# First full version of the fused adjacency-biased attention layer with residual layernorm: hand-synchronised projections with DRAM spill, SBUF-resident edge bias, per-head attention pipeline

A Trainium2 kernel in raw Bass, reviewed for correctness before it was run.

## The reference

~~~python
import numpy as np
import jax
import jax.numpy as jnp
def _softmax(x, axis=-1):
    return jax.nn.softmax(x, axis=axis)
def _gelu(x):
    return jax.nn.gelu(x, approximate=True)
def _silu(x):
    return jax.nn.silu(x)
def _sigmoid(x):
    return jax.nn.sigmoid(x)
def _layernorm(x, axis=-1, eps=1e-05):
    m = jnp.mean(x, axis=axis, keepdims=True)
    v = jnp.var(x, axis=axis, keepdims=True)
    return (x - m) / jnp.sqrt(v + eps)
def _scatter_add(tgt, idx, src, axis=0):
    return tgt.at[idx].add(src)
def _segment_sum(src, seg, n):
    return jax.ops.segment_sum(src, seg, n)
kernel_name = 'mk_adj_resnorm_d1_adj_r2_7b90ea'
def setup_inputs(seed: int=0):
    np.random.seed(seed)
    _w = jnp.asarray
    def _rec_inputs():
        import jax
        import jax.numpy as jnp
        _gk = jax.random.key(seed)
        x = -0.000929 + 1 * jax.random.normal(jax.random.fold_in(_gk, 1), (1354, 256), jnp.float32)
        _w = (1.0 + jnp.arange(1354, dtype=jnp.float32)) ** (-0.5)
        _w = _w / _w.mean()
        _pij = jnp.clip(0.0118168 * _w[:, None] * _w[None, :], 0.0, 1.0)
        _a = jax.random.uniform(jax.random.fold_in(_gk, 2), (1354, 1354)) < _pij
        _af = _a.astype(jnp.float32)
        _af = _af * jax.random.uniform(jax.random.fold_in(_gk, 3), (1354, 1354), jnp.float32, 0.05, 5.22011)
        adj = _af
        return (x, adj)
    x, adj = _rec_inputs()
    def _L0_gnn_setup():
        import jax, jax.numpy as jnp
        import numpy as np
        N = 1024
        HID = 256
        H = 8
        key = jax.random.key(seed)
        ks = jax.random.split(key, 8)
        x = jax.random.normal(ks[0], (N, HID), dtype=jnp.float32)
        sp = jax.random.normal(ks[1], (N, N), dtype=jnp.float32)
        zero_mask = jax.random.uniform(ks[2], (N, N)) < 0.2
        spatial_encoding = jnp.where(zero_mask, 0.0, sp)
        edge_encoding = jax.random.normal(ks[3], (N, N), dtype=jnp.float32)
        s = 1.0 / np.sqrt(HID)
        Wq = jax.random.normal(ks[4], (HID, HID * H), dtype=jnp.float32) * s
        Wk = jax.random.normal(ks[5], (HID, HID * H), dtype=jnp.float32) * s
        Wv = jax.random.normal(ks[6], (HID, HID * H), dtype=jnp.float32) * s
        Wout = jax.random.normal(ks[7], (HID * H, HID), dtype=jnp.float32) * (1.0 / np.sqrt(HID * H))
        return {'x': x, 'spatial_encoding': spatial_encoding, 'edge_encoding': edge_encoding, 'Wq': Wq, 'Wk': Wk, 'Wv': Wv, 'Wout': Wout}
    _L0_gnn_all = _L0_gnn_setup()
    _L0_gnn_in = {k: v for k, v in _L0_gnn_all.items() if k in ('Wq', 'Wk', 'Wv', 'Wout')}
    del _L0_gnn_all
    return {'x': x, 'adj': adj, 'L0_gnn_Wq': _L0_gnn_in['Wq'], 'L0_gnn_Wk': _L0_gnn_in['Wk'], 'L0_gnn_Wv': _L0_gnn_in['Wv'], 'L0_gnn_Wout': _L0_gnn_in['Wout']}
def reference(x, adj, L0_gnn_Wq, L0_gnn_Wk, L0_gnn_Wv, L0_gnn_Wout):
    import jax
    import jax.numpy as jnp
    def _L0_gnn_ref(x, spatial_encoding, edge_encoding, Wq, Wk, Wv, Wout):
        import jax, jax.numpy as jnp
        import numpy as np
        N = 1024
        HID = 256
        H = 8
        n, d = x.shape
        h = Wq.shape[1] // d
        scale = d ** (-0.5)
        q = (x @ Wq).reshape(h, n, d)
        k = (x @ Wk).reshape(h, n, d)
        v = (x @ Wv).reshape(h, n, d)
        a = jnp.einsum('hnd,hmd->hnm', q, k) * scale
        a = a + spatial_encoding + edge_encoding
        mask = spatial_encoding == 0.0
        a = jnp.where(mask, -1000000.0, a)
        a = jax.nn.softmax(a, axis=-1)
        a = jnp.where(mask, 0.0, a)
        out = jnp.einsum('hnm,hmd->hnd', a, v)
        out = out.transpose(1, 0, 2).reshape(n, h * d)
        return out @ Wout
    x = _layernorm(x + _L0_gnn_ref(x, adj, adj, L0_gnn_Wq, L0_gnn_Wk, L0_gnn_Wv, L0_gnn_Wout), axis=-1)
    return x
_drawn_inputs = setup_inputs
def setup_inputs(seed=0):
    import zlib
    import numpy as np
    out = dict(_drawn_inputs(seed))
    spreads = {}
    factors = {}
    for name, (base, spread) in spreads.items():
        noise = np.random.default_rng([zlib.crc32(name.encode()), seed]).standard_normal(out[name].shape)
        drawn = base * np.exp(spread * noise) if base else spread * noise
        out[name] = jnp.asarray(drawn.astype(out[name].dtype))
    for name, factor in factors.items():
        out[name] = (out[name] * factor).astype(out[name].dtype)
    return out
~~~

## The kernel

A first version; none has passed the check yet.

The kernel computes all eight heads of masked attention over 1354 nodes, folds each head's slice of Wout into V, adds the result to x and layernorms it on one core with explicit semaphores. Phase one turns x, projects K, Q and V·Wout per head through three two-bank PSUM sets, and spills them to DRAM. Phase two keeps the transformed adjacency resident in SBUF and runs a software pipeline of scores, bias and row minimum, exp, transpose, PV and accumulate over eleven row tiles per head. Float32r hi/lo splits with three matmul terms keep the products close to fp32.

~~~python
import concourse.bass as bass
from concourse import mybir
from contextlib import ExitStack
FP32 = mybir.dt.float32
F32R = mybir.dt.float32r
ACT = mybir.ActivationFunctionType
ALU = mybir.AluOpType
N = 1354
D = 256
H = 8
P = 128
C = H
DC = D // P
TILES = -(-N // P)
NP = TILES * P
LAST = N - (TILES - 1) * P
WIN = N // C + 1
HALF = 4
NODES_HALF = HALF * N // C
PAD = 8
W1 = PAD + NP
BANK = 512
SETS = 3
GROUPS = 15
USES = GROUPS // SETS
TERMS = ((0, 0), (0, 1), (1, 0))
MASKED = 1e30
FLOOR = 1e6
NOFLOOR = 3e38
EPS = 1e-5
def program(nc, x, adj, wq, wk, wv, wout, y):
    kscr = nc.dram_tensor("k_spill", (H, P, DC, N), FP32, kind="Internal").ap()
    qscr = nc.dram_tensor("q_spill", (H, P, DC, NP), FP32, kind="Internal").ap()
    vscr = nc.dram_tensor("v_spill", (H, P, TILES * D), FP32, kind="Internal").ap()
    base = -(-nc.sbuf_base // 32) * 32
    class Region:
        at = base
        def __init__(self, size):
            size = -(-size // 32) * 32
            self.start, self.end = Region.at, Region.at + size
            Region.at = self.end
            self.next = self.start
        def put(self, name, shape, dt):
            size = 4
            for s in shape[1:]:
                size *= s
            size = -(-size // 32) * 32
            assert self.next + size <= self.end, name
            t = nc.alloc_sbuf_tensor_at(name, shape, dt, offset=self.next)
            self.next += size
            return t
        def again(self):
            self.next = self.start
            return self
    keep = Region(TILES * D * 4 + P * 4 + 1280)
    acc = keep.put("acc", [P, TILES, D], FP32)
    ident = keep.put("ident", [P, P], FP32)
    nmin = keep.put("nmin", [P, 2], FP32)
    dsum = keep.put("dsum", [P, 2], FP32)
    eabs = keep.put("eabs", [P, 2], FP32)
    den = keep.put("den", [P, 2], FP32)
    rden = keep.put("rden", [P, 2], FP32)
    nabs = keep.put("nabs", [P, TILES], FP32)
    floor = keep.put("floor", [P, TILES], FP32)
    minus_floor = keep.put("minus_floor", [P, 1], FP32)
    eps = keep.put("eps", [P, 1], FP32)
    stats = keep.put("stats", [P, TILES, 6], FP32)
    mv = keep.put("mv", [P, TILES, 2], FP32)
    std = keep.put("std", [P, TILES], FP32)
    rstd = keep.put("rstd", [P, TILES], FP32)
    r = Region(4 * DC * C * D * 4)
    wk2 = [r.put(f"wk_{s}", [P, DC, C * D], F32R) for s in ("hi", "lo")]
    wq2 = [r.put(f"wq_{s}", [P, DC, C * D], F32R) for s in ("hi", "lo")]
    edge = r.again().put("edge", [P, TILES, N], FP32)
    r = Region(2 * DC * C * D * 4)
    wv2 = [r.put(f"wv_{s}", [P, DC, C * D], F32R) for s in ("hi", "lo")]
    r.again()
    k2 = [r.put(f"k_{s}", [P, DC, N], F32R) for s in ("hi", "lo")]
    q2 = [[r.put(f"q_{s}{b}", [P, DC, P], F32R) for s in ("hi", "lo")] for b in range(2)]
    r = Region(2 * DC * W1 * 4)
    vt2 = [r.put(f"vt_{s}", [P, DC, W1], F32R) for s in ("hi", "lo")]
    r.again()
    pt2 = [[r.put(f"pt_{s}{b}", [P, NP], F32R) for s in ("hi", "lo")] for b in range(2)]
    r = Region(2 * TILES * D * 4)
    xt2 = [r.put(f"xt_{s}", [P, DC, N], F32R) for s in ("hi", "lo")]
    r.again()
    v2 = [r.put(f"v_{s}", [P, TILES * D], F32R) for s in ("hi", "lo")]
    r = Region(4 * W1 * 4)
    kq_out = [r.put(f"kq_out{i}", [P, W1], FP32) for i in range(4)]
    r.again()
    prob = [r.put(f"prob{b}", [P, NP], FP32) for b in range(2)]
    qraw = r.put("qraw", [P, DC, NP], FP32)
    r = Region(2 * TILES * D * 4)
    land = [r.put(f"land{b}", [P, C * D], FP32) for b in range(2)]
    vp_out = r.again().put("vp_out", [P, TILES * D], FP32)
    vraw = r.again().put("vraw", [P, TILES * D], FP32)
    kraw = r.put("kraw", [P, DC, N], FP32)
    r = Region(3 * DC * D * 4)
    wo_raw = r.put("wo_raw", [P, DC, D], FP32)
    wo2 = [r.put(f"wo_{s}", [P, DC, D], F32R) for s in ("hi", "lo")]
    absent = r.again().put("absent", [P, N], FP32)
    with ExitStack() as ctx:
        ps = ctx.enter_context(nc.psum_tensor("ps", [P, 8 * BANK], FP32))
        sets = [ps[:, 2 * s * BANK:2 * (s + 1) * BANK].rearrange("p (c n) -> p c n", c=4) for s in range(SETS)]
        score = ps[:, 0:N]
        ptp = ps[:, 3 * BANK:3 * BANK + NP]
        pv = [ps[:, (6 + b) * BANK:(6 + b) * BANK + D] for b in range(2)]
        xtp = [ps[:, 0:N], ps[:, 3 * BANK:3 * BANK + N]]
        def sem(name):
            return ctx.enter_context(nc.semaphore(name))
        x_clear, x_loaded, ident_made, x_turned = sem("x_clear"), sem("x_loaded"), sem("ident_made"), sem("x_turned")
        xt_hi, xt_ready = sem("xt_hi"), sem("xt_ready")
        w_loaded = [sem(f"w_loaded{b}") for b in range(2)]
        wk_hi, wk_ready, w_hi, w_ready = sem("wk_hi"), sem("wk_ready"), sem("w_hi"), sem("w_ready")
        pads_clear = sem("pads_clear")
        wo_loaded, wo_hi, wo_ready = sem("wo_loaded"), sem("wo_hi"), sem("wo_ready")
        set_full = [sem(f"set_full{s}") for s in range(SETS)]
        set_free = [sem(f"set_free{s}") for s in range(SETS)]
        vt_hi = sem("vt_hi")
        kq_spilled = [sem(f"kq_spilled{i}") for i in range(4)]
        vp_spilled = sem("vp_spilled")
        adj_loaded = [sem(f"adj_loaded{b}") for b in range(3)]
        edge_clear, absent_known, edge_ready = sem("edge_clear"), sem("absent_known"), sem("edge_ready")
        no_absent, floor_ready = sem("no_absent"), sem("floor_ready")
        prob_clear, consts = sem("prob_clear"), sem("consts")
        k_loaded, q_loaded, v_loaded = sem("k_loaded"), sem("q_loaded"), sem("v_loaded")
        k_hi, k_ready, v_hi, v_ready = sem("k_hi"), sem("k_ready"), sem("v_hi"), sem("v_ready")
        q_hi, q_ready = sem("q_hi"), sem("q_ready")
        scored, biased, exped, guarded = sem("scored"), sem("biased"), sem("exped"), sem("guarded")
        turned, pt_hi, pt_ready = sem("turned"), sem("pt_hi"), sem("pt_ready")
        summed, rden_ready, pv_done, added = sem("summed"), sem("rden_ready"), sem("pv_done"), sem("added")
        stat_done, mean_done, std_done, rstd_done, normed, stored = (
            sem("stat_done"), sem("mean_done"), sem("std_done"), sem("rstd_done"), sem("normed"), sem("stored"))
        def use(g, head):
            return head * USES + g // SETS
        def window(t, h4):
            return t[:, bass.ds(PAD - 2 * h4, WIN * C)].rearrange("p (i c) -> p i c", c=C)
        def tile_loop(eng, step):
            with eng.Fori(0, 4) as pair:
                for b in range(2):
                    step(pair * 2 + 1 + b, (1 + b) % 2)
        block = ctx.enter_context(nc.Block())
        @block.sync
        def _(sp):
            sp.dma_start(acc[:, 0:TILES - 1, :], x[0:(TILES - 1) * P, :].rearrange("(t p) d -> p t d", p=P)
                         ).then_inc(x_loaded, 16)
            sp.wait_ge(x_clear, 1)
            sp.dma_start(acc[0:LAST, TILES - 1, :], x[(TILES - 1) * P:N, :]).then_inc(x_loaded, 16)
            for n, (w, k) in enumerate((w, k) for w in (wk, wq, wv) for k in range(DC)):
                if 2 <= n < 4:
                    sp.wait_ge(wk_ready, n - 1)
                if n >= 4:
                    sp.wait_ge(w_ready, n - 3)
                sp.dma_start(land[n % 2][:, :], w[k * P:(k + 1) * P, :]).then_inc(w_loaded[n % 2], 16)
            with sp.Fori(0, 2) as hh:
                with sp.Fori(0, HALF) as h4:
                    head = hh * HALF + h4
                    sp.wait_ge(wo_ready, head)
                    sp.dma_start(wo_raw[:, :, :], wout[bass.ds(head * D, D), :].rearrange("(c p) n -> p c n", p=P)
                                 ).then_inc(wo_loaded, 16)
                    for i in range(4):
                        for g in (2 * i, 2 * i + 1):
                            sp.wait_ge(set_free[g % SETS], use(g, head) + 1)
                        if i < DC:
                            sp.dma_start(kscr[bass.ds(head, 1), :, i, :].rearrange("a p n -> (a p) n"),
                                         kq_out[i][:, PAD:PAD + N]).then_inc(kq_spilled[i], 16)
                        else:
                            sp.dma_start(qscr[bass.ds(head, 1), :, i - DC, :].rearrange("a p n -> (a p) n"),
                                         kq_out[i][:, PAD:PAD + NP]).then_inc(kq_spilled[i], 16)
                    for g in range(12, GROUPS):
                        sp.wait_ge(set_free[g % SETS], use(g, head) + 1)
                    sp.dma_start(vscr[bass.ds(head, 1), :, :].rearrange("a p n -> (a p) n"), vp_out[:, :]
                                 ).then_inc(vp_spilled, 16)
            sp.wait_ge(wo_loaded, 16 * H)
            for i in range(4):
                sp.wait_ge(kq_spilled[i], 16 * H)
            sp.dma_start(kraw[:, :, :], kscr[0]).then_inc(k_loaded, 16)
            sp.wait_ge(set_full[1], use(7, H - 1) + 1)
            for t in range(TILES - 1):
                sp.dma_start(edge[:, t, :], adj[t * P:(t + 1) * P, :]).then_inc(adj_loaded[t % 3], 16)
                if t == 0:
                    sp.dma_start(qraw[:, :, :], qscr[0]).then_inc(q_loaded, 16)
                if t == 1:
                    sp.wait_ge(vp_spilled, 16 * H)
                    sp.dma_start(vraw[:, :], vscr[0]).then_inc(v_loaded, 16)
            sp.wait_ge(edge_clear, 1)
            sp.dma_start(edge[0:LAST, TILES - 1, :], adj[(TILES - 1) * P:N, :]
                         ).then_inc(adj_loaded[(TILES - 1) % 3], 16)
            with sp.Fori(1, H) as h:
                sp.wait_ge(k_ready, h * DC)
                sp.dma_start(kraw[:, :, :], kscr[bass.ds(h, 1)].rearrange("a p c n -> (a p) c n")
                             ).then_inc(k_loaded, 16)
                sp.wait_ge(v_ready, h)
                sp.dma_start(vraw[:, :], vscr[bass.ds(h, 1)].rearrange("a p n -> (a p) n")).then_inc(v_loaded, 16)
                sp.wait_ge(q_ready, h * TILES)
                sp.dma_start(qraw[:, :, :], qscr[bass.ds(h, 1)].rearrange("a p c n -> (a p) c n")
                             ).then_inc(q_loaded, 16)
            for t in range(TILES):
                rows = P if t < TILES - 1 else LAST
                sp.wait_ge(normed, t + 1)
                sp.dma_start(y[t * P:t * P + rows, :], acc[0:rows, t, :]).then_inc(stored, 16)
            sp.wait_ge(stored, 16 * TILES)
        @block.gpsimd
        def _(pool):
            nc.gpsimd.memset(acc[:, TILES - 1, :], 0.0).then_inc(x_clear, 1)
            nc.gpsimd.memset(ident[:, :], 0.0).then_inc(ident_made, 1)
            pool.wait_ge(ident_made, 1)
            nc.gpsimd.affine_select(out=ident[:, :], in_=ident[:, :], compare_op=ALU.not_equal, fill=1.0, base=0,
                                    pattern=[[-1, P]], channel_multiplier=1).then_inc(ident_made, 1)
            nc.gpsimd.memset(minus_floor[:, :], -FLOOR).then_inc(consts, 1)
            nc.gpsimd.memset(eps[:, :], EPS).then_inc(consts, 1)
            for t in kq_out:
                nc.gpsimd.memset(t[:, :], 0.0).then_inc(pads_clear, 1)
            for t in vt2:
                nc.gpsimd.memset(t[:, :, :].bitcast(FP32), 0.0).then_inc(pads_clear, 1)
            for n in range(2, 6):
                parts, k = (wq2, wq2, wv2, wv2)[n - 2], n % 2
                pool.wait_ge(w_loaded[n % 2], 16 * (n // 2 + 1))
                nc.gpsimd.tensor_copy(parts[0][:, k, :], land[n % 2][:, :]).then_inc(w_hi, 1)
                pool.wait_ge(w_hi, n - 1)
                nc.gpsimd.tensor_tensor(parts[1][:, k, :], land[n % 2][:, :], parts[0][:, k, :].bitcast(FP32),
                                        ALU.subtract).then_inc(w_ready, 1)
            with pool.Fori(0, H) as head:
                pool.wait_ge(wo_loaded, head * 16 + 16)
                pool.wait_ge(set_full[2], head * USES)
                nc.gpsimd.tensor_copy(wo2[0][:, :, :], wo_raw[:, :, :]).then_inc(wo_hi, 1)
                pool.wait_ge(wo_hi, head + 1)
                nc.gpsimd.tensor_tensor(wo2[1][:, :, :], wo_raw[:, :, :], wo2[0][:, :, :].bitcast(FP32),
                                        ALU.subtract).then_inc(wo_ready, 1)
            pool.wait_ge(set_full[1], use(7, H - 1) + 1)
            nc.gpsimd.memset(edge[:, TILES - 1, :], 0.0).then_inc(edge_clear, 1)
            for i in range(4):
                pool.wait_ge(kq_spilled[i], 16 * H)
            for b in range(2):
                nc.gpsimd.memset(prob[b][:, N:NP], 0.0).then_inc(prob_clear, 1)
            pool.wait_ge(set_full[2], use(11, H - 1) + 1)
            with pool.Fori(0, H) as h:
                def stage(t, b):
                    src = qraw[:, :, bass.ds(t * P, P)]
                    nc.gpsimd.tensor_copy(q2[b][0][:, :, :], src).then_inc(q_hi, 1)
                    pool.wait_ge(q_hi, h * TILES + t + 1)
                    nc.gpsimd.tensor_tensor(q2[b][1][:, :, :], src, q2[b][0][:, :, :].bitcast(FP32),
                                            ALU.subtract).then_inc(q_ready, 1)
                def step(t, b):
                    pool.wait_ge(scored, h * TILES + t)
                    stage(t + 1, 1 - b)
                pool.wait_ge(q_loaded, h * 16 + 16)
                pool.wait_ge(scored, h * TILES)
                stage(0, 0)
                stage(1, 1)
                tile_loop(pool, step)
                step(TILES - 2, 1)
        @block.scalar
        def _(act):
            for k in range(DC):
                act.wait_ge(x_turned, k + 1)
                nc.scalar.activation(xt2[0][:, k, :], xtp[k], ACT.Copy).then_inc(xt_hi, 1)
            for k in range(DC):
                act.wait_ge(w_loaded[k], 16)
                nc.scalar.activation(wk2[0][:, k, :], land[k][:, :], ACT.Copy).then_inc(wk_hi, 1)
            act.wait_ge(pads_clear, 6)
            with act.Fori(0, 2) as hh:
                with act.Fori(0, HALF) as h4:
                    head = hh * HALF + h4
                    for g in range(12):
                        m, dc, cg = g // 4, g // 2 % 2, g % 2
                        src = sets[g % SETS][:, :, 0:WIN].rearrange("p c i -> p i c")
                        act.wait_ge(set_full[g % SETS], use(g, head) + 1)
                        if m < 2:
                            i = m * DC + dc
                            act.wait_ge(kq_spilled[i], head * 16)
                            nc.scalar.activation(window(kq_out[i], h4)[:, :, 4 * cg:4 * cg + 4], src, ACT.Copy,
                                                 scale=1.0 if m == 0 else -0.5 * D ** -0.5
                                                 ).then_inc(set_free[g % SETS], 1)
                        else:
                            nc.scalar.activation(window(vt2[0][:, dc, :], h4)[:, :, 4 * cg:4 * cg + 4], src,
                                                 ACT.Copy).then_inc(vt_hi, 1)
            act.wait_ge(consts, 2)
            act.wait_ge(set_full[2], use(11, H - 1) + 1)
            with act.Fori(0, H) as h:
                def turn(t, b, before):
                    act.wait_ge(turned, h * TILES + t + 1)
                    act.wait_ge(pv_done, before)
                    nc.scalar.activation(pt2[b][0][:, :], ptp, ACT.Copy).then_inc(pt_hi, 1)
                def exp(t, b):
                    act.wait_ge(biased, h * TILES + t + 1)
                    nc.scalar.activation(prob[b][:, 0:N], prob[b][:, 0:N], ACT.Exp, bias=nmin[:, b:b + 1],
                                         scale=-1.0, accum_out=dsum[:, b:b + 1]).then_inc(exped, 1)
                    nc.scalar.activation(eabs[:, b:b + 1], nmin[:, b:b + 1], ACT.Exp, bias=minus_floor[:, :]
                                         ).then_inc(guarded, 1)
                def step(t, b):
                    turn(t, b, h * TILES + t - 1)
                    exp(t + 1, 1 - b)
                act.wait_ge(k_loaded, h * 16 + 16)
                act.wait_ge(scored, h * TILES)
                for dc in range(DC):
                    nc.scalar.activation(k2[0][:, dc, :], kraw[:, dc, :], ACT.Copy).then_inc(k_hi, 1)
                act.wait_ge(v_loaded, h * 16 + 16)
                act.wait_ge(pv_done, h * TILES)
                nc.scalar.activation(v2[0][:, :], vraw[:, :], ACT.Copy).then_inc(v_hi, 1)
                exp(0, 0)
                turn(0, 0, h * TILES)
                exp(1, 1)
                turn(1, 1, h * TILES)
                exp(2, 0)
                turn(2, 0, h * TILES + 1)
                exp(3, 1)
                with act.Fori(1, 4) as pair:
                    step(pair * 2 + 1, 1)
                    step(pair * 2 + 2, 0)
                step(TILES - 2, 1)
                turn(TILES - 1, 0, h * TILES + TILES - 2)
            act.wait_ge(mean_done, TILES)
            nc.scalar.activation(std[:, :], mv[:, :, 1], ACT.Sqrt, bias=eps[:, :]).then_inc(std_done, 1)
        @block.vector
        def _(dve):
            for k in range(DC):
                dve.wait_ge(xt_hi, k + 1)
                nc.vector.tensor_tensor(xt2[1][:, k, :], xtp[k], xt2[0][:, k, :].bitcast(FP32), ALU.subtract
                                        ).then_inc(xt_ready, 1)
            for k in range(DC):
                dve.wait_ge(wk_hi, k + 1)
                nc.vector.tensor_tensor(wk2[1][:, k, :], land[k][:, :], wk2[0][:, k, :].bitcast(FP32),
                                        ALU.subtract).then_inc(wk_ready, 1)
            dve.wait_ge(pads_clear, 6)
            with dve.Fori(0, 2) as hh:
                with dve.Fori(0, HALF) as h4:
                    head = hh * HALF + h4
                    for g in range(8, 12):
                        dc, cg = g // 2 % 2, g % 2
                        src = sets[g % SETS][:, :, 0:WIN].rearrange("p c i -> p i c")
                        hi, lo = (window(v[:, dc, :], h4)[:, :, 4 * cg:4 * cg + 4] for v in vt2)
                        dve.wait_ge(vt_hi, head * 4 + g - 7)
                        nc.vector.tensor_tensor(lo, src, hi.bitcast(FP32), ALU.subtract
                                                ).then_inc(set_free[g % SETS], 1)
                    for g in range(12, GROUPS):
                        t0 = (g - 12) * 4
                        n = min(4, TILES - t0)
                        dve.wait_ge(set_full[g % SETS], use(g, head) + 1)
                        dve.wait_ge(vp_spilled, head * 16)
                        nc.vector.tensor_copy(vp_out[:, t0 * D:(t0 + n) * D].rearrange("p (c n) -> p c n", n=D),
                                              sets[g % SETS][:, 0:n, :]).then_inc(set_free[g % SETS], 1)
            dve.wait_ge(prob_clear, 2)
            def find_edges(t):
                dve.wait_ge(adj_loaded[t % 3], 16 * (t // 3 + 1))
                if t == TILES - 1:
                    dve.wait_ge(edge_clear, 1)
                if t:
                    dve.wait_ge(edge_ready, t)
                nc.vector.tensor_scalar(absent[:, :], edge[:, t, :], 0.0, 0.0, ALU.is_equal, ALU.add,
                                        accum_out=nabs[:, t:t + 1]).then_inc(absent_known, 1)
                dve.wait_ge(absent_known, t + 1)
                nc.vector.scalar_tensor_tensor(out=edge[:, t, :], in0=absent[:, :], scalar=MASKED / 2,
                                               in1=edge[:, t, :], op0=ALU.mult, op1=ALU.subtract
                                               ).then_inc(edge_ready, 1)
                nc.vector.tensor_scalar(floor[:, t:t + 1], nabs[:, t:t + 1], 0.0, NOFLOOR, ALU.is_equal, ALU.mult
                                        ).then_inc(no_absent, 1)
                dve.wait_ge(no_absent, t + 1)
                nc.vector.tensor_scalar(floor[:, t:t + 1], floor[:, t:t + 1], FLOOR, None, ALU.max
                                        ).then_inc(floor_ready, 1)
                dve.wait_ge(edge_ready, t + 1)
                dve.wait_ge(floor_ready, t + 1)
            def split_k(h):
                for dc in range(DC):
                    dve.wait_ge(k_hi, h * DC + dc + 1)
                    nc.vector.tensor_tensor(k2[1][:, dc, :], kraw[:, dc, :], k2[0][:, dc, :].bitcast(FP32),
                                            ALU.subtract).then_inc(k_ready, 1)
            def attend(h, first, last):
                def bias(t, b, before):
                    if first:
                        find_edges(t)
                    dve.wait_ge(scored, h * TILES + t + 1)
                    dve.wait_ge(turned, before)
                    nc.vector.tensor_tensor_reduce(
                        out=prob[b][:, 0:N], in0=score, in1=row(edge, t), scale=2.0, scalar=floor_of(t),
                        op0=ALU.add, op1=ALU.min, accum_out=nmin[:, b:b + 1]).then_inc(biased, 1)
                def row(buf, t):
                    if isinstance(t, int):
                        return buf[:, t, :]
                    return buf[:, bass.ds(t, 1), :].rearrange("p a n -> p (a n)")
                def floor_of(t):
                    return floor[:, t:t + 1] if isinstance(t, int) else floor[:, bass.ds(t, 1)]
                def absent_of(t):
                    return nabs[:, t:t + 1] if isinstance(t, int) else nabs[:, bass.ds(t, 1)]
                def low(t, b):
                    dve.wait_ge(pt_hi, h * TILES + t + 1)
                    nc.vector.tensor_tensor(pt2[b][1][:, :], ptp, pt2[b][0][:, :].bitcast(FP32), ALU.subtract
                                            ).then_inc(pt_ready, 1)
                    dve.wait_ge(exped, h * TILES + t + 1)
                    dve.wait_ge(guarded, h * TILES + t + 1)
                    nc.vector.scalar_tensor_tensor(out=den[:, b:b + 1], in0=eabs[:, b:b + 1], scalar=absent_of(t),
                                                   in1=dsum[:, b:b + 1], op0=ALU.mult, op1=ALU.add
                                                   ).then_inc(summed, 1)
                    dve.wait_ge(summed, h * TILES + t + 1)
                    nc.vector.reciprocal(rden[:, b:b + 1], den[:, b:b + 1]).then_inc(rden_ready, 1)
                def add(t, b):
                    dve.wait_ge(pv_done, h * TILES + t + 1)
                    dve.wait_ge(rden_ready, h * TILES + t + 1)
                    nc.vector.scalar_tensor_tensor(out=row(acc, t), in0=pv[b], scalar=rden[:, b:b + 1],
                                                   in1=row(acc, t), op0=ALU.mult, op1=ALU.add).then_inc(added, 1)
                def step(t, b):
                    bias(t + 1, 1 - b, h * TILES + t)
                    low(t, b)
                    add(t - 1, 1 - b)
                if first:
                    split_k(h)
                else:
                    dve.wait_ge(added, h * TILES)
                bias(0, 0, h * TILES)
                dve.wait_ge(v_hi, h + 1)
                nc.vector.tensor_tensor(v2[1][:, :], vraw[:, :], v2[0][:, :].bitcast(FP32), ALU.subtract
                                        ).then_inc(v_ready, 1)
                bias(1, 1, h * TILES)
                low(0, 0)
                if first:
                    for t in range(1, TILES - 2):
                        step(t, t % 2)
                else:
                    tile_loop(dve, step)
                step(TILES - 2, 1)
                low(TILES - 1, 0)
                if not last:
                    split_k(h + 1)
                add(TILES - 2, 1)
                add(TILES - 1, 0)
            attend(0, True, False)
            with dve.Fori(1, H - 1) as h:
                attend(h, False, False)
            attend(H - 1, False, True)
            dve.wait_ge(added, H * TILES)
            for t in range(TILES):
                nc.vector.bn_stats(stats[:, t, :], acc[:, t, :]).then_inc(stat_done, 1)
            for t in range(TILES):
                dve.wait_ge(stat_done, t + 1)
                nc.vector.bn_aggr(mv[:, t, :], stats[:, t, :]).then_inc(mean_done, 1)
            dve.wait_ge(std_done, 1)
            nc.vector.reciprocal(rstd[:, :], std[:, :]).then_inc(rstd_done, 1)
            dve.wait_ge(rstd_done, 1)
            for t in range(TILES):
                nc.vector.tensor_scalar(acc[:, t, :], acc[:, t, :], mv[:, t, 0:1], rstd[:, t:t + 1],
                                        ALU.subtract, ALU.mult).then_inc(normed, 1)
        @block.tensor
        def _(pe):
            pe.wait_ge(x_loaded, 32)
            pe.wait_ge(ident_made, 2)
            for k in range(DC):
                for t in range(TILES):
                    rows = P if t < TILES - 1 else LAST
                    last = nc.tensor.transpose(xtp[k][:, t * P:t * P + rows], acc[0:rows, t, k * P:(k + 1) * P],
                                               ident[0:rows, 0:rows])
                last.then_inc(x_turned, 1)
            pe.wait_ge(xt_ready, DC)
            with pe.Fori(0, 2) as hh:
                with pe.Fori(0, HALF) as h4:
                    head = hh * HALF + h4
                    for g in range(12):
                        m, dc, cg = g // 4, g // 2 % 2, g % 2
                        w2 = (wk2, wq2, wv2)[m]
                        if g == 0:
                            pe.wait_ge(wk_ready, DC)
                        if g == 4:
                            pe.wait_ge(w_ready, DC)
                        if g == 8:
                            pe.wait_ge(w_ready, 2 * DC)
                        pe.wait_ge(set_free[g % SETS], use(g, head))
                        for c in range(4):
                            col = (4 * cg + c) * D + dc * P
                            for n, (k, (a, b)) in enumerate((k, ab) for k in range(DC) for ab in TERMS):
                                last = nc.tensor.matmul(
                                    sets[g % SETS][:, c, 0:WIN], w2[a][:, k, col:col + P],
                                    xt2[b][:, k, bass.ds(hh * NODES_HALF + h4 * (N // C), WIN)],
                                    start=n == 0, stop=n == 5)
                        last.then_inc(set_full[g % SETS], 1)
                    for g in (9, 10, 11):
                        pe.wait_ge(set_free[g % SETS], use(g, head) + 1)
                    pe.wait_ge(wo_ready, head + 1)
                    for g in range(12, GROUPS):
                        pe.wait_ge(set_free[g % SETS], use(g, head))
                        for t in range((g - 12) * 4, min((g - 11) * 4, TILES)):
                            at = PAD + t * P
                            for n, (dc, (a, b)) in enumerate((dc, ab) for dc in range(DC) for ab in TERMS):
                                last = nc.tensor.matmul(sets[g % SETS][:, t % 4, :], vt2[a][:, dc, at:at + P],
                                                        wo2[b][:, dc, :], start=n == 0, stop=n == 5)
                        last.then_inc(set_full[g % SETS], 1)
            for s in range(SETS):
                pe.wait_ge(set_free[s], H * USES)
            with pe.Fori(0, H) as h:
                def scores(t, b):
                    pe.wait_ge(q_ready, h * TILES + t + 1)
                    pe.wait_ge(biased, h * TILES + t)
                    for n0 in range(0, N, BANK):
                        n1 = min(n0 + BANK, N)
                        for n, (dc, (i, j)) in enumerate((dc, ij) for dc in range(DC) for ij in TERMS):
                            last = nc.tensor.matmul(score[:, n0:n1], q2[b][i][:, dc, :], k2[j][:, dc, n0:n1],
                                                    start=n == 0, stop=n == 5)
                    last.then_inc(scored, 1)
                def turn(t, b):
                    pe.wait_ge(exped, h * TILES + t + 1)
                    pe.wait_ge(pt_ready, h * TILES + t)
                    for k in range(TILES):
                        last = nc.tensor.transpose(ptp[:, k * P:(k + 1) * P], prob[b][:, k * P:(k + 1) * P],
                                                   ident[:, :])
                    last.then_inc(turned, 1)
                def attend(t, b, before):
                    pe.wait_ge(pt_ready, h * TILES + t + 1)
                    pe.wait_ge(added, before)
                    for k in range(TILES):
                        for n, (i, j) in enumerate(TERMS):
                            last = nc.tensor.matmul(pv[b], pt2[b][i][:, k * P:(k + 1) * P],
                                                    v2[j][:, k * D:(k + 1) * D],
                                                    start=k == 0 and n == 0, stop=k == TILES - 1 and n == 2)
                    last.then_inc(pv_done, 1)
                def step(t, b):
                    scores(t + 1, 1 - b)
                    turn(t, b)
                    attend(t - 1, 1 - b, h * TILES + t - 2)
                pe.wait_ge(k_ready, h * DC + DC)
                scores(0, 0)
                scores(1, 1)
                turn(0, 0)
                scores(2, 0)
                turn(1, 1)
                pe.wait_ge(v_ready, h + 1)
                attend(0, 0, h * TILES)
                scores(3, 1)
                turn(2, 0)
                attend(1, 1, h * TILES)
                with pe.Fori(1, 4) as pair:
                    step(pair * 2 + 1, 1)
                    step(pair * 2 + 2, 0)
                step(TILES - 2, 1)
                turn(TILES - 1, 0)
                attend(TILES - 2, 1, h * TILES + TILES - 3)
                attend(TILES - 1, 0, h * TILES + TILES - 2)
def kernel(x, adj, L0_gnn_Wq, L0_gnn_Wk, L0_gnn_Wv, L0_gnn_Wout):
    import numpy as np
    import concourse.bacc as bacc
    from concourse.bass_utils import run_bass_kernel_spmd as run
    nc = bacc.Bacc("TRN2", target_bir_lowering=False, num_devices=1)
    arrays, args = {}, []
    for name, a in (("x", x), ("adj", adj), ("wq", L0_gnn_Wq), ("wk", L0_gnn_Wk), ("wv", L0_gnn_Wv),
                    ("wout", L0_gnn_Wout)):
        a = np.ascontiguousarray(a)
        arrays["in_" + name] = a
        args.append(nc.dram_tensor("in_" + name, a.shape, mybir.dt.from_np(a.dtype), kind="ExternalInput").ap())
    args.append(nc.dram_tensor("out_y", (N, D), FP32, kind="ExternalOutput").ap())
    program(nc, *args)
    return run(nc, [arrays], core_ids=[0]).results[0]["out_y"]
~~~

## The check

The check is the build for the chip, then a run in the instruction-level simulator with its race detector on. The run must end, and the outputs must be finite and agree with the reference within bounds. The ways it can end:

A. it passes
B. a data race: two accesses to the same memory (SBUF, PSUM or DRAM) that nothing orders, a PSUM bank conflict among them
C. a semaphore race: a wait that different increments can meet, or an increment or clear that is not ordered with a wait and can change what the wait sees
D. deadlock or hang: instructions wait on each other for ever, whether the build finds the cycle, the simulator stops, or the run times out
E. NaN or inf turns up in an output or on the way
F. wrong values: finite, but they differ from the reference by more than the check allows
G. a read of memory that was never written or still holds another tile's data, or an access out of bounds
H. the build refuses the kernel: no space, an operand or instruction that the hardware rules do not allow, or a check of the builder such as low-precision accumulation
I. the chip stops the program with an error

## The review, before the run

**Layout.** Head h starts at virtual node 1354h, which is x row `hh*677 + h4*169` with offset `2*h4`. `window` places node 8i+c-2·h4 at `PAD` plus that index. The last x window ends at 677+507+170 = 1354, exactly N. The widest write ends at 1368, inside W1 = 1416. The regions sum to 207,872 bytes per partition, under about 208 KiB if `sbuf_base` is small.

**PSUM sets.** Each set is filled five times per head, `use(g, head)` = 5·head + g//3. ACT frees g<8 and DVE frees g≥8. PE waits for the previous free before each refill, so the two engines' increments on `set_free` are ordered. `vt2` is complete before g=12 through the waits on g=9, 10 and 11; g=8 is implied by g=11. `score` (banks 0–2), `ptp` (3–5) and `pv` (6, 7) follow only after `set_free` reaches 40.

**Overlays.**
- `edge` over wk/wq waits `set_full[1]` ≥ 38, the last Q group.
- `k2` and `q2` over wv wait `set_full[2]` ≥ 39.
- `prob` and `qraw` over `kq_out` wait all four `kq_spilled` ≥ 128.
- `vraw` over `vp_out` waits `vp_spilled` ≥ 128.
- `pt2`, `v2` and `absent` are ordered through PE's progress.

**Attention pipeline.**
- `scores(t)` waits `biased` ≥ 11h+t.
- `bias(t+1)` waits `turned` ≥ 11h+t, which protects `prob`.
- ACT's `turn(t)` waits `pv_done` ≥ 11h+t-1, which protects `pt2`.
- `attend(t-1)` waits `added` ≥ 11h+t-2, which protects `pv`.
- `nmin`, `dsum` and `eabs` are covered by `guarded`, `summed` and DVE order.

At the head boundary, DVE's `split_k(h+1)` needs only `k_hi`. ACT issues that before its `pv_done` wait, and PE's last two attends need only adds 0–8. No cycle is visible.

**Other loads.** `w_loaded` is split in two, and each reuse waits for `wk_ready` or `w_ready`. `kq_spilled` has one semaphore per buffer. `k_loaded`, `q_loaded` and `v_loaded` never have two DMAs in flight. `x_loaded` and `stored` are waited only at their totals.

**Numerics.** The score carries -0.5/16 and `edge` holds -adj or 5e29, so scale 2 gives the negated logit or 1e30. An all-absent row gets `nmin` = 1e6, `eabs` = 1 and `den` = 1354, with zero probabilities. Padding rows stay finite, and `prob[:, N:NP]` is zeroed. The float32r path and the FP32 memset of `vt2` through `bitcast` leave some build risk.

**Least trusted: `adj_loaded`.** SP issues `sp.dma_start(edge[:, t, :], ...).then_inc(adj_loaded[t % 3], 16)` for t = 0..9 with no wait that limits DMAs in flight per semaphore. The only wait inside that loop is `vp_spilled`, after t=1, and it says nothing about adjacency loads. The `edge_clear` wait before t=10 does not help either.

So tiles 0, 3, 6 and 9 can all be outstanding on `adj_loaded[0]`. Tiles 1, 4, 7 and 10 share the second semaphore, and 2, 5 and 8 the third.

DVE consumes intermediate values: `dve.wait_ge(adj_loaded[t % 3], 16 * (t // 3 + 1))`. For t=0 it waits for 16. Twelve increments from tile 0 and four from tile 3 meet that, as do sixteen from tile 3 alone. `find_edges(0)` would then read `edge[:, 0, :]` before it has landed.

The Trainium skill, "DMA: Bandwidth & Descriptors", says one issuing engine's DMAs need not complete in order, and that a wait can pass early when two in flight share a semaphore. It asks for one semaphore per in-flight slot. With these intermediate values awaited, three semaphores would suffice only if the issue of t+3 waited for tile t, for example on `edge_ready` or on `adj_loaded` itself. No line does that. The `edge_ready` waits are on DVE and do not hold SP back.

The design escapes only if the detector counts DMAs of one queue as ordered.

Chances: A 0.16, B 0.08, C 0.62, D 0.02, E 0.01, F 0.03, G 0.01, H 0.06, I 0.01.

Forecast: C

## The result

The version failed with a semaphore race.

~~~text
SemaphoreRace: DVE (I-730) waits for semaphore $128 adj_loaded0 >= 16, which can be met by SP (I-194) (incremented it to 16) and also by SP (I-206) (incremented it to 64): on hardware the wait may pass after either.
~~~

## The repair

A later version passed the same check. Against the failing version:

~~~diff
--- before.py
+++ after.py
@@ -52,9 +52,11 @@
         def again(self):
             self.next = self.start
             return self
-    keep = Region(TILES * D * 4 + P * 4 + 1280)
+    keep = Region(TILES * D * 4 + P * 4 + DC * D * 4 + 1280)
     acc = keep.put("acc", [P, TILES, D], FP32)
     ident = keep.put("ident", [P, P], FP32)
+    zeros = keep.put("zeros", [P, DC, D], FP32)
+    gate = keep.put("gate", [P, 1], FP32)
     nmin = keep.put("nmin", [P, 2], FP32)
     dsum = keep.put("dsum", [P, 2], FP32)
     eabs = keep.put("eabs", [P, 2], FP32)
@@ -119,10 +121,11 @@
         vt_hi = sem("vt_hi")
         kq_spilled = [sem(f"kq_spilled{i}") for i in range(4)]
         vp_spilled = sem("vp_spilled")
-        adj_loaded = [sem(f"adj_loaded{b}") for b in range(3)]
+        adj_loaded = [sem(f"adj_loaded{b}") for b in range(TILES)]
         edge_clear, absent_known, edge_ready = sem("edge_clear"), sem("absent_known"), sem("edge_ready")
         no_absent, floor_ready = sem("no_absent"), sem("floor_ready")
         prob_clear, consts = sem("prob_clear"), sem("consts")
+        zeros_made = sem("zeros_made")
         k_loaded, q_loaded, v_loaded = sem("k_loaded"), sem("q_loaded"), sem("v_loaded")
         k_hi, k_ready, v_hi, v_ready = sem("k_hi"), sem("k_ready"), sem("v_hi"), sem("v_ready")
         q_hi, q_ready = sem("q_hi"), sem("q_ready")
@@ -159,7 +162,7 @@
                     sp.dma_start(wo_raw[:, :, :], wout[bass.ds(head * D, D), :].rearrange("(c p) n -> p c n", p=P)
                                  ).then_inc(wo_loaded, 16)
                     for i in range(4):
-                        for g in (2 * i, 2 * i + 1):
+                        for g in (2 * i + 1, 2 * i):
                             sp.wait_ge(set_free[g % SETS], use(g, head) + 1)
                         if i < DC:
                             sp.dma_start(kscr[bass.ds(head, 1), :, i, :].rearrange("a p n -> (a p) n"),
@@ -169,7 +172,7 @@
                                          kq_out[i][:, PAD:PAD + NP]).then_inc(kq_spilled[i], 16)
                     for g in range(12, GROUPS):
                         sp.wait_ge(set_free[g % SETS], use(g, head) + 1)
-                    sp.dma_start(vscr[bass.ds(head, 1), :, :].rearrange("a p n -> (a p) n"), vp_out[:, :]
+                    sp.dma_start(vscr[bass.ds(head, 1)].rearrange("a p n -> (a p) n"), vp_out[:, :]
                                  ).then_inc(vp_spilled, 16)
             sp.wait_ge(wo_loaded, 16 * H)
             for i in range(4):
@@ -177,7 +180,7 @@
             sp.dma_start(kraw[:, :, :], kscr[0]).then_inc(k_loaded, 16)
             sp.wait_ge(set_full[1], use(7, H - 1) + 1)
             for t in range(TILES - 1):
-                sp.dma_start(edge[:, t, :], adj[t * P:(t + 1) * P, :]).then_inc(adj_loaded[t % 3], 16)
+                sp.dma_start(edge[:, t, :], adj[t * P:(t + 1) * P, :]).then_inc(adj_loaded[t], 16)
                 if t == 0:
                     sp.dma_start(qraw[:, :, :], qscr[0]).then_inc(q_loaded, 16)
                 if t == 1:
@@ -185,7 +188,7 @@
                     sp.dma_start(vraw[:, :], vscr[0]).then_inc(v_loaded, 16)
             sp.wait_ge(edge_clear, 1)
             sp.dma_start(edge[0:LAST, TILES - 1, :], adj[(TILES - 1) * P:N, :]
-                         ).then_inc(adj_loaded[(TILES - 1) % 3], 16)
+                         ).then_inc(adj_loaded[TILES - 1], 16)
             with sp.Fori(1, H) as h:
                 sp.wait_ge(k_ready, h * DC)
                 sp.dma_start(kraw[:, :, :], kscr[bass.ds(h, 1)].rearrange("a p c n -> (a p) c n")
@@ -207,6 +210,7 @@
             pool.wait_ge(ident_made, 1)
             nc.gpsimd.affine_select(out=ident[:, :], in_=ident[:, :], compare_op=ALU.not_equal, fill=1.0, base=0,
                                     pattern=[[-1, P]], channel_multiplier=1).then_inc(ident_made, 1)
+            nc.gpsimd.memset(zeros[:, :, :], 0.0).then_inc(zeros_made, 1)
             nc.gpsimd.memset(minus_floor[:, :], -FLOOR).then_inc(consts, 1)
             nc.gpsimd.memset(eps[:, :], EPS).then_inc(consts, 1)
             for t in kq_out:
@@ -220,10 +224,11 @@
                 pool.wait_ge(w_hi, n - 1)
                 nc.gpsimd.tensor_tensor(parts[1][:, k, :], land[n % 2][:, :], parts[0][:, k, :].bitcast(FP32),
                                         ALU.subtract).then_inc(w_ready, 1)
+            pool.wait_ge(zeros_made, 1)
             with pool.Fori(0, H) as head:
                 pool.wait_ge(wo_loaded, head * 16 + 16)
                 pool.wait_ge(set_full[2], head * USES)
-                nc.gpsimd.tensor_copy(wo2[0][:, :, :], wo_raw[:, :, :]).then_inc(wo_hi, 1)
+                nc.gpsimd.tensor_tensor(wo2[0][:, :, :], wo_raw[:, :, :], zeros[:, :, :], ALU.add).then_inc(wo_hi, 1)
                 pool.wait_ge(wo_hi, head + 1)
                 nc.gpsimd.tensor_tensor(wo2[1][:, :, :], wo_raw[:, :, :], wo2[0][:, :, :].bitcast(FP32),
                                         ALU.subtract).then_inc(wo_ready, 1)
@@ -236,20 +241,17 @@
             pool.wait_ge(set_full[2], use(11, H - 1) + 1)
             with pool.Fori(0, H) as h:
                 def stage(t, b):
-                    src = qraw[:, :, bass.ds(t * P, P)]
-                    nc.gpsimd.tensor_copy(q2[b][0][:, :, :], src).then_inc(q_hi, 1)
+                    src = qraw[:, :, t * P:(t + 1) * P]
+                    nc.gpsimd.tensor_tensor(q2[b][0][:, :, :], src, zeros[:, :, 0:P], ALU.add).then_inc(q_hi, 1)
                     pool.wait_ge(q_hi, h * TILES + t + 1)
                     nc.gpsimd.tensor_tensor(q2[b][1][:, :, :], src, q2[b][0][:, :, :].bitcast(FP32),
                                             ALU.subtract).then_inc(q_ready, 1)
-                def step(t, b):
-                    pool.wait_ge(scored, h * TILES + t)
-                    stage(t + 1, 1 - b)
                 pool.wait_ge(q_loaded, h * 16 + 16)
                 pool.wait_ge(scored, h * TILES)
-                stage(0, 0)
-                stage(1, 1)
-                tile_loop(pool, step)
-                step(TILES - 2, 1)
+                for t in range(TILES):
+                    if t >= 2:
+                        pool.wait_ge(scored, h * TILES + t - 1)
+                    stage(t, t % 2)
         @block.scalar
         def _(act):
             for k in range(DC):
@@ -342,7 +344,7 @@
                                               sets[g % SETS][:, 0:n, :]).then_inc(set_free[g % SETS], 1)
             dve.wait_ge(prob_clear, 2)
             def find_edges(t):
-                dve.wait_ge(adj_loaded[t % 3], 16 * (t // 3 + 1))
+                dve.wait_ge(adj_loaded[t], 16)
                 if t == TILES - 1:
                     dve.wait_ge(edge_clear, 1)
                 if t:
@@ -359,7 +361,6 @@
                 nc.vector.tensor_scalar(floor[:, t:t + 1], floor[:, t:t + 1], FLOOR, None, ALU.max
                                         ).then_inc(floor_ready, 1)
                 dve.wait_ge(edge_ready, t + 1)
-                dve.wait_ge(floor_ready, t + 1)
             def split_k(h):
                 for dc in range(DC):
                     dve.wait_ge(k_hi, h * DC + dc + 1)
@@ -371,24 +372,18 @@
                         find_edges(t)
                     dve.wait_ge(scored, h * TILES + t + 1)
                     dve.wait_ge(turned, before)
+                    nc.vector.memset(gate[:, :], 0.0)
+                    dve.wait_ge(floor_ready, t + 1)
                     nc.vector.tensor_tensor_reduce(
-                        out=prob[b][:, 0:N], in0=score, in1=row(edge, t), scale=2.0, scalar=floor_of(t),
+                        out=prob[b][:, 0:N], in0=score, in1=edge[:, t, :], scale=2.0, scalar=floor[:, t:t + 1],
                         op0=ALU.add, op1=ALU.min, accum_out=nmin[:, b:b + 1]).then_inc(biased, 1)
-                def row(buf, t):
-                    if isinstance(t, int):
-                        return buf[:, t, :]
-                    return buf[:, bass.ds(t, 1), :].rearrange("p a n -> p (a n)")
-                def floor_of(t):
-                    return floor[:, t:t + 1] if isinstance(t, int) else floor[:, bass.ds(t, 1)]
-                def absent_of(t):
-                    return nabs[:, t:t + 1] if isinstance(t, int) else nabs[:, bass.ds(t, 1)]
                 def low(t, b):
                     dve.wait_ge(pt_hi, h * TILES + t + 1)
                     nc.vector.tensor_tensor(pt2[b][1][:, :], ptp, pt2[b][0][:, :].bitcast(FP32), ALU.subtract
                                             ).then_inc(pt_ready, 1)
                     dve.wait_ge(exped, h * TILES + t + 1)
                     dve.wait_ge(guarded, h * TILES + t + 1)
-                    nc.vector.scalar_tensor_tensor(out=den[:, b:b + 1], in0=eabs[:, b:b + 1], scalar=absent_of(t),
+                    nc.vector.scalar_tensor_tensor(out=den[:, b:b + 1], in0=eabs[:, b:b + 1], scalar=nabs[:, t:t + 1],
                                                    in1=dsum[:, b:b + 1], op0=ALU.mult, op1=ALU.add
                                                    ).then_inc(summed, 1)
                     dve.wait_ge(summed, h * TILES + t + 1)
@@ -396,8 +391,8 @@
                 def add(t, b):
                     dve.wait_ge(pv_done, h * TILES + t + 1)
                     dve.wait_ge(rden_ready, h * TILES + t + 1)
-                    nc.vector.scalar_tensor_tensor(out=row(acc, t), in0=pv[b], scalar=rden[:, b:b + 1],
-                                                   in1=row(acc, t), op0=ALU.mult, op1=ALU.add).then_inc(added, 1)
+                    nc.vector.scalar_tensor_tensor(out=acc[:, t, :], in0=pv[b], scalar=rden[:, b:b + 1],
+                                                   in1=acc[:, t, :], op0=ALU.mult, op1=ALU.add).then_inc(added, 1)
                 def step(t, b):
                     bias(t + 1, 1 - b, h * TILES + t)
                     low(t, b)
@@ -412,12 +407,8 @@
                                         ).then_inc(v_ready, 1)
                 bias(1, 1, h * TILES)
                 low(0, 0)
-                if first:
-                    for t in range(1, TILES - 2):
-                        step(t, t % 2)
-                else:
-                    tile_loop(dve, step)
-                step(TILES - 2, 1)
+                for t in range(1, TILES - 1):
+                    step(t, t % 2)
                 low(TILES - 1, 0)
                 if not last:
                     split_k(h + 1)
~~~

## Which parts matter

Each of these was run through the same check:

- the repair without its part at lines 226 to 252 (from `nc.gpsimd.tensor_copy(wo2[0][:, :, :], wo_raw[:, :, :]).then_inc(wo_hi`) of the failing version: passed the check
- only the part of the repair at lines 162 to 180 (from `for g in (2 * i, 2 * i + 1):`) of the failing version: was refused by the build ("IndexError: list index out of range /   line 547, in kernel: program(nc, *args) /   line 143, in program: @block.sync")
- the repair without its part at lines 188 to 223 (from `).then_inc(adj_loaded[(TILES - 1) % 3], 16)`) of the failing version: read memory that it had not written, or went out of bounds ("RuntimeError: Attempt to read data for sbuf tensor zeros_51 (id: 8) accessed memory that's uninitialized")
- the repair without its part at lines 345 to 384 (from `dve.wait_ge(adj_loaded[t % 3], 16 * (t // 3 + 1))`) of the failing version: deadlocked ("DeadlockException: Deadlock detected! / simulate(): machine quiescent with 44 timeline(s) still parked — deadlock: /   core 0 I-2059: parked on DeviceAcquire { device: Engine { engine: PE, component: WAIT_STAGE }, role: OTHER, parts: DeviceParts { mask: 65535, mode: 0 } }")
- only the part of the repair at lines 55 to 126 (from `keep = Region(TILES * D * 4 + P * 4 + 1280)`) of the failing version: failed with a semaphore race, as before
- only the part of the repair at lines 391 to 420 (from `nc.vector.scalar_tensor_tensor(out=den[:, b:b + 1], in0=eabs[:, b:b + `) of the failing version: failed with a semaphore race, as before

## Why

**The fault.** SP issues the adjacency loads back to back with `.then_inc(adj_loaded[t % 3], 16)`. DVE consumes them with `dve.wait_ge(adj_loaded[t % 3], 16 * (t // 3 + 1))`. Only three semaphores serve eleven tiles, and no wait holds back the load of tile t+3 until tile t has been consumed. The one wait inside the SP loop, on `vp_spilled`, concerns V.

`adj_loaded[0]` belongs to t = 0, 3, 6 and 9, so its increments bring it to 16, 32, 48 and 64. For t = 0 DVE waits for 16. That threshold is meant for the first load, but any of the four can supply part or all of it.

**The message.** It names I-194 (to 16) and I-206 (to 64). From t = 0 the SP lines are: load 0, the `qraw` load, load 1, the `vp_spilled` wait, the `vraw` load, then loads 2 to 9. If each line takes one number, t = 0 is I-194 and t = 9 is I-206. That agrees with 64 being the fourth increment of 16. Why the tool names this pair and not t = 3 or 6 is not shown.

**What removes it.** Four pieces act together:
- `for b in range(TILES)` in the semaphore list;
- `.then_inc(adj_loaded[t], 16)`;
- `.then_inc(adj_loaded[TILES - 1], 16)` for the last tile;
- `dve.wait_ge(adj_loaded[t], 16)`.

Each semaphore now has one producer, and its total is 16. A wait for 16 can only mean that this tile has landed. This cures the ordering; it does not merely quiet the check.

**What the runs of parts show.**
- The part with the longer list alone (lines 55 to 126, which also adds `zeros`, `gate` and `zeros_made`) still races, because the increments and waits still index modulo 3.
- Lines 162 to 180 alone give an `IndexError`: `adj_loaded[t]` runs past a list of three.
- Without lines 345 to 384 the run deadlocks. In code order, SP increments `adj_loaded[0]` only for t = 0, giving 16. DVE later reaches `find_edges(3)`, which still asks it for 16 · (3 // 3 + 1) = 32. No instruction adds the rest, so DVE never passes, and PE's waits for DVE's later work cannot be met. The message shows only a parked PE instruction; the DVE wait is counted from the code.
- Without lines 188 to 223 the run stops on unwritten `zeros`, because the memset is in that part. The last tile would also still signal `adj_loaded[1]` while DVE waits on `adj_loaded[10]`; the run stopped before showing this.

**What is not needed.** The repair passes without lines 226 to 252, so the additions of `zeros` in place of `tensor_copy`, and the unrolled `stage` loop, are not needed. Without their readers, `zeros` and `zeros_made` do no work for the cure. Lines 391 to 420 alone leave the race; they replace dynamic slices and loops by static ones and touch no adjacency semaphore. The repair was not run without them, so whether it needs them is open.

**What stays open.** The swapped order `(2 * i + 1, 2 * i)`, the `gate` memset and the moved `floor_ready` wait share parts with lines of the cure and were never separated. Whether any of them is needed is not settled. Nor is it settled whether the four semaphore pieces alone would pass (not run), since the tool reported a single fault.

## On a chip

Yes, it could do harm: the Trainium skill, "DMA: Bandwidth & Descriptors", records that two DMAs in flight on one semaphore can let a wait pass before the earlier one has fully landed, with stale partitions observed on trn2. By the code, `find_edges` would then build the mask and bias from old bytes of `edge`, and bytes landing late could overwrite its in-place result with raw adjacency. How often the timing allows this for this kernel is not shown.

## The review in hindsight

The review was right in cause and letter. The deciding step was to ask what limits the DMAs in flight per semaphore: "So tiles 0, 3, 6 and 9 can all be outstanding on `adj_loaded[0]`." It then closed the escape by checking the waits near the loop, noting that `vp_spilled` "says nothing about adjacency loads" and that the `edge_ready` waits "are on DVE and do not hold SP back". It worked out the very wait that the tool reports, for 16 at t = 0.

It illustrated the race with tile 3, while the message names the increment to 64, which counts out to tile 9. Both are cases of the same sharing.

The one doubt it left about this fault, whether the detector treats DMAs of one queue as ordered, was answered by the result: both increments named come from SP, and the tool still reports a race.

It also separated this semaphore from those whose reuse is gated. `w_loaded` waits for `wk_ready` or `w_ready` before each reuse, and `kq_spilled` has one semaphore per buffer. The passing repair leaves those schemes as they were.

## What to carry to other kernels

For every DMA semaphore, list all its increments and ask whether a later one can be in flight when an intermediate value is awaited. Where loads rotate over a few semaphores and intermediate values are awaited, check that the issuer waits, before it uses a semaphore again, for the earlier load on it to have landed (on that semaphore or on the load's consumer); otherwise give each outstanding load its own semaphore. When the scheme changes, change the list, every increment and every wait together: here partial edits gave the same race and an index error, and a repair that kept the old wait deadlocked.
